# A change to a kernel

A Trainium2 kernel in raw Bass. Each change is traced through the code before it is run; then its result is given, and at the end why.

## The inputs

From the reference program:

~~~python
kernel_name = 'mk_seq_preln_d2_jaxref_r8_7530a3'
~~~

The reference program's inputs, by name, type and shape:

~~~text
L0_attn_h: float32 [4, 1024, 128]
L0_attn_Wqvk: float32 [128, 384]
L0_attn_Wo: float32 [128, 128]
L0_ffn_router_w: float32 [128, 8]
L0_ffn_gate_proj: float32 [8, 128, 352]
L0_ffn_up_proj: float32 [8, 128, 352]
L0_ffn_down_proj: float32 [8, 352, 128]
L1_attn_w_q: float32 [128, 128]
L1_attn_w_k: float32 [128, 32]
L1_attn_w_v: float32 [128, 32]
L1_attn_w_o: float32 [128, 128]
L1_attn_g: float32 [128]
L1_ffn_W1: float32 [128, 512]
L1_ffn_b1: float32 [512]
L1_ffn_quantum_phases: float32 [512]
L1_ffn_quantum_weights_real: float32 [512]
L1_ffn_quantum_weights_imag: float32 [512]
L1_ffn_W2: float32 [512, 128]
L1_ffn_b2: float32 [128]
~~~

## The kernel

This version passes the check below. Parts that the changes do not touch are left out, as marked.

~~~python
from contextlib import ExitStack
import numpy as np
import concourse.bass as bass
from concourse import mybir
F32 = mybir.dt.float32
I32 = mybir.dt.int32
BF16 = mybir.dt.bfloat16
ALU = mybir.AluOpType
ACT = mybir.ActivationFunctionType
AX = mybir.AxisListType.X
P = 128
B, S, D = 4, 1024, 128
H, HD, KV = 16, 8, 4
T = B * S // P
GT = 4
NG = T // GT
GW = GT * P
E, F0 = 8, 352
FCH = [(0, 128), (128, 128), (256, 96)]
F0P = 384
NGRP = 2
GU = NG // NGRP
TILES = (2 * GU * GW + E * (P - 1)) // P
CAP = GU * GW
# ... lines 25 to 31 stand in the diff
RMS_EPS = float(np.finfo(np.float32).eps)
SCALE = 1.0 / float(np.sqrt(D))
MASKED = -1e30
NQ = B * 4
# ... lines 36 to 39 left out
PR = 8
HALF = 512
TWO_PI = 2.0 * np.pi
# ... lines 43 to 47 left out
AT_ONE = 1
class Chain:
    def __init__(self, eng, sem, own_wait=False):
        self.eng, self.sem, self.start, self.n, self.own_wait = eng, sem, 0, 0, own_wait
    def done(self, ins):
        self.n += 1
        ins.then_inc(self.sem, 1)
        self.eng.wait_ge(self.sem, self.start + self.n)
        if self.own_wait:
            self.eng.nop(nofuse=True)
class Heads:
# ... lines 59 to 72 left out
    def order(self, letters):
        out, count, borrowed = [], dict.fromkeys("abpmsctn", 0), []
        for at, letter in enumerate(letters):
# ... lines 76 to 91 left out
            else:
                kind = {"n": "ON", "s": "MC"}[letter]
# ... lines 94 to 101 left out
EARLY = {
    "tensor": [{}, {1: (0, 0), 3: (0, 1), 6: (0, 2), 7: (1, 0), 9: (1, 1)}],
# ... lines 104 to 147 stand in the diff
          W1, b1, phases, w_real, w_imag, W2, b2, rope, out):
    q_parts = [nc.dram_tensor(f"q_parts{l}", (SPL, P, B * S), BF16, kind="Internal").ap() for l in range(2)]
    k_parts = [nc.dram_tensor(f"k_parts{l}", (SPL, r, B * S), BF16, kind="Internal").ap()
               for l, r in enumerate((P, KV * HD))]
    dispatch = [nc.dram_tensor(f"dispatch{g}", ((E + 1) * CAP, ROW), F32, kind="Internal").ap() for g in range(NGRP)]
# ... lines 153 to 155 left out
    with ExitStack() as ctx:
        def sb(name, shape, dt=F32):
            return ctx.enter_context(nc.sbuf_tensor(name, shape, dt))
        def sem(name):
            return ctx.enter_context(nc.semaphore(name))
# ... lines 161 to 163 left out
        Q = sb("Q", [P, SLOTS, 4, S], BF16)
        K = sb("K", [P, SLOTS, 4, S], BF16)
        V = sb("V", [P, SLOTS, 8, 4 * (HD + 1)])
        probs = sb("probs", [P, PR, HALF])
# ... lines 168 to 173 left out
        spare = Q[:, :, :, :].rearrange("p s j n -> p (s j n)").bitcast(F32)
        hT_all = spare[:, 0:B * S]
        def part(at, *dims):
            n = int(np.prod(dims))
            flat = spare[:, at:at + n]
            if len(dims) == 3:
# ... lines 180 to 189 stand in the diff
        hid, arg, turns = (spare_k[:, n * FC * GW:(n + 1) * FC * GW].rearrange("p (c n) -> p c n", c=FC)
                           for n in range(3))
# ... lines 192 to 239 left out
        exped = sb("exped", [P, 2, GT, E])
        rank = sb("rank", [P, GU, GT, E])
# ... lines 242 to 248 left out
        mv_r = sb("mv_r", [P, NG, GT, 2])
# ... lines 250 to 254 left out
        index = sb("index", [P, GU, 2, GT], I32)
# ... lines 256 to 258 left out
        t_expert = sb("t_expert", [P, TILES])
# ... lines 260 to 263 left out
        expert_of = sb("expert_of", [P, NGRP, TILES], I32)
        skip = sb("skip", [P, NGRP, TILES], I32)
        meta = sb("meta", [P, TS, 2])
        target = sb("target", [P, TS], I32)
        lower = sb("lower", [P, E, E])
        rc = sb("rc", [P, GT, E])
        r1 = sb("r1", [P, GT])
        r2 = sb("r2", [P, GT])
# ... lines 272 to 282 left out
        ps = ctx.enter_context(nc.psum_tensor("ps", [P, 8, 512], F32))
# ... lines 284 to 288 left out
        x_in = [sem(f"x_in{b}") for b in range(B)]
        wqvk_in, w_in = sem("wqvk_in"), sem("w_in")
        consts, k_ones = sem("consts"), sem("k_ones")
        rstd_first = sem("rstd_first")
        vec, pool_own = sem("vector_own"), sem("gpsimd_own")
# ... lines 294 to 299 left out
        s = [{n: sem(f"{n}{l}") for n in names} for l in range(2)]
        for l in range(2):
            s[l]["parts_written"] = [sem(f"parts_written{l}_{half}") for half in range(2)]
        loaded = [[sem(f"loaded{l}_{k}") for k in range(SLOTS)] for l in range(2)]
        pre = {n: sem("pre_" + n) for n in
               ("turned", "copied", "small", "small_read", "stats", "rstd", "normed", "exped", "picked", "indexed",
                "tables")}
        scattered = [sem(f"scattered{v}") for v in range(GU)]
# ... lines 308 to 314 stand in the diff
              ("attn_staged", "a_turned", "a_ready", "wo_out", "added", "stats", "rstd", "normed", "turned", "h_ready",
               "hidden", "arg", "hid", "turns", "reduced", "sine", "mixed", "relu", "y_out", "y_ready", "stored")}
        theta = {n: sem("theta_" + n) for n in ("reduced", "sines")}
# ... lines 318 to 334 left out
        def _(sp):
            for b in range(B):
                tiles = slice(b * BT, (b + 1) * BT)
                sp.dma_start(x[:, tiles, :], x_dram[:, tiles, :]).then_inc(x_in[b], 16)
            for semaphore in starting:
                sp.sem_inc(semaphore, 1)
            sp.sem_inc(ff["y_out"], FC)
            def load_tile(g, t):
                n = TILES * g + t
                k = n % TS
                if t == 0:
                    sp.wait_ge(pre["tables"], g + 1)
                    for v in range(GU):
                        sp.wait_ge(scattered[v], 16 * 2 * GT * (g + 1))
                if n >= TS:
                    sp.wait_ge(ex["turned"], n - TS + 1)
                    sp.wait_ge(ex["y_ready"], n - TS + 1)
                    sp.wait_ge(ex["target"], n - TS + 1)
                row = sp.value_load(row_of[0:1, g, t:t + 1], min_val=0, max_val=(E + 1) * CAP - P)
                expert = sp.value_load(expert_of[0:1, g, t:t + 1], min_val=0, max_val=E - 1)
                sp.dma_start(x_tile[:, k, :], dispatch[g][bass.ds(row, P), 0:D]).then_inc(tile_in[k], 16)
                sp.dma_start(meta[:, k, :], dispatch[g][bass.ds(row, P), bass.ds(expert * 2 + D, 2)])\
                    .then_inc(tile_in[k], 16)
            def load_back(u):
# ... lines 359 to 366 stand in the diff
                sp.dma_start(y_in[:, par, :, :, :], tokens_of[:, u * GT:(u + 1) * GT, :, :]).then_inc(y_loaded[par], 16)
            for l in range(2):
                sl = s[l]
                def load(b, q):
                    for a in range(SPL):
                        heads = q_parts[l][a, :, bass.ts(b, S)].rearrange("(h i) n -> i h n", i=HD)
                        heads = heads[:, 4 * q:4 * q + 4, :] if l == 0 else heads[:, q:H:KV, :]
                        for r in range(SPL):
                            row = (a * SPL + r) * HD
                            sp.dma_start(Q[row:row + HD, q, :, :], heads).then_inc(loaded[l][q], 16)
                            keys = k_parts[l][r, :, bass.ts(b, S)].rearrange("(h i) n -> i h n", i=HD)
                            keys = keys[:, 4 * q:4 * q + 4, :] if l == 0 else keys[:, q:q + 1, :]
                            sp.dma_start(K[row:row + HD, q, 0:keys.shape[1], :], keys).then_inc(loaded[l][q], 16)
                    w = (HD + 1) * (4 if l == 0 else 1)
                    sp.dma_start(V[:, q, :, 0:w], v1[:, bass.ts(b, 8), w * q:w * q + w]).then_inc(loaded[l][q], 16)
                def negmax_rows(q, g):
                    sp.wait_ge(sl["negmaxT_ready"], g + 1)
                    sp.dma_start(Q[CROSS:KROWS, q, :, :].rearrange("c j (i n) -> c (j i) n", n=P),
                                 negmaxT[:, :]).then_inc(sl["negmax_rows"], 16)
                sp.wait_ge(k_ones, 2)
                sp.wait_ge(sl["v_taken"], 2 + AT_ONE)
                for half in range(2):
                    sp.wait_ge(sl["parts_written"][half], 32)
                for q in range(2):
                    load(0, q)
                sp.wait_ge(sl["v_taken"], NG + AT_ONE)
# ... lines 393 to 420 left out
        def _(pool):
# ... lines 422 to 450 left out
            def inverse(ready, done, u, tmp=rtmp[:, :], var=mv[:, :, 1], to=rstd[:, :]):
                pool.wait_ge(ready, u + 1)
# ... lines 453 to 479 stand in the diff
                for b in range(B):
                    pool.wait_ge(s[0]["stats_ready"], b + 1)
# ... lines 482 to 486 left out
            def inverse_rms(u):
                pool.wait_ge(s[1]["stats_ready"], u + 1)
                apart(pool)
                var = mv1[:, :, 1]
                own.done(pool.tensor_scalar(rtmp1[:, :], var, LN_EPS, 1.0, ALU.add, ALU.mult))
                own.done(pool.tensor_tensor(rms[:, :], rtmp1[:, :], power[:, :], ALU.pow))
                own.done(pool.tensor_tensor(rtmp1[:, :], var, rms[:, :], ALU.mult))
                own.done(pool.tensor_tensor(rtmp1[:, :], rtmp1[:, :], rms[:, :], ALU.mult))
                own.done(pool.tensor_scalar(rtmp1[:, :], rtmp1[:, :], RMS_EPS, 1.0, ALU.add, ALU.mult))
                own.done(pool.tensor_tensor(rtmp1[:, :], rtmp1[:, :], power[:, :], ALU.pow))
                own.done(pool.tensor_tensor(rstd_all[:, bass.ts(u, GT)], rms[:, :], rtmp1[:, :], ALU.mult))
                pool.sem_inc(s[1]["rstd_ready"], 1)
            def write_parts(l):
                sl = s[l]
                rows_k = P if l == 0 else KV * HD
# ... lines 502 to 507 stand in the diff
                        pool.dma_start(k_parts[l][:, :, bass.ts(u, GW)].rearrange("c p n -> p c n"),
                                       parts[0:rows_k, half, 1, :, :]).then_inc(sl["parts_written"][half], 16)
# ... lines 510 to 515 left out
            for n in range(NGRP * (E + 1) * CAP // (FILL * P)):
                g, c = n % NGRP, n // NGRP
                pool.wait_ge(s[0]["attn_done"], n + 1 + AT_ONE)
                place_of = dispatch[g][c * FILL * P:(c + 1) * FILL * P, :].rearrange("(p r) w -> p (r w)", p=P)
                pool.dma_start(place_of, some).then_inc(filled, 16)
            pool.wait_ge(filled, 16 * NGRP * (E + 1) * CAP // (FILL * P))
            for step in range(LAST):
                route(0, step)
            pool.wait_ge(s[0]["attn_done"], 2 * NQ + AT_ONE)
# ... lines 525 to 527 left out
            for g in range(NGRP):
                for t in range(TILES):
                    if g == 0:
                        route(1, t)
                    elif t in TAKE:
                        inverse_rms(TAKE.index(t))
                    if g or t >= 2:
# ... lines 535 to 542 stand in the diff
                apart(pool)
                own.done(pool.tensor_scalar(turns[:, c, :], arg[:, c, :], 1.0, ROUND, ALU.mult, ALU.add))
                pool.tensor_scalar(turns[:, c, :], turns[:, c, :], -ROUND, 1.0,
                                   ALU.add, ALU.mult).then_inc(ff["turns"], 1)
            def add_b2(u):
                pool.wait_ge(ff["stored"], 16 * u + AT_ONE)
# ... lines 549 to 568 left out
        def _(pe):
            def turn(src, bank, done):
                for k in range(GT):
                    last = pe.transpose(ps[:, bank, k * P:(k + 1) * P], src[:, k, :], ident[:, :])
                last.then_inc(done, 1)
            def project(l):
# ... lines 575 to 581 left out
                def turned(u, half):
# ... lines 583 to 609 left out
            def attention(l):
                sl, hd = s[l], LAYERS[l]
                G, nB = hd.G, 4 * hd.G
                rows = HD + 1
# ... lines 614 to 692 left out
                def batch(b, final):
                    for q in range(4):
# ... lines 695 to 697 left out
                        for ev in hd.events:
# ... lines 699 to 714 left out
                            elif ev[0] == "PV":
                                pv(g, q, ev[1])
                                if final and q == 3 and l == 0:
                                    pe.wait_ge(sl["max_done"], 32 * NQ)
                                    route(0, ev[1])
                                elif final and q == 3 and ev[1] in EARLY["tensor"][l]:
                                    pe.wait_ge(sl["max_done"], 32 * NQ)
                                    ff_prepare(*EARLY["tensor"][l][ev[1]], early=True)
                            elif ev[0] == "MT" and more_1:
                                free(ev[2], g)
                                pe.wait_ge(sl["attn_done"], 2 * g + ev[3] + AT_ONE)
                                negmax_turn(g + 1, turn_bank(ev[2]))
                            elif ev[0] == "OT":
                                free(ev[2], g)
                                pe.wait_ge(sl["attn_done"], 2 * g + ev[1] + AT_ONE)
                                pe.wait_ge(sl["negmaxT_ready"], g + 1 + (ev[3] if more_1 else 0))
                                out_turn(g, ev[1], turn_bank(ev[2]))
                pe.wait_ge(sl["rest_done"] if l == 0 else sl["qk_sb"], 2 * NG + AT_ONE)
                pe.wait_ge(sl["v_taken"], NG + AT_ONE)
# ... lines 734 to 736 left out
                pe.wait_ge(sl["attn_done"], 2 * NQ + AT_ONE)
            def route(g, step):
# ... lines 739 to 760 stand in the diff
                    elif kind == "PF":
                        v = u % GU
                        pe.wait_ge(pre["picked"], u + 1)
# ... lines 764 to 769 left out
                    last.then_inc(pre["small"], 1)
            def turn_tile(n):
                k = n % TS
                pe.wait_ge(tile_in[k], 32 * (n // TS + 1))
                if n >= 1:
                    pe.wait_ge(ex["h_ready"], n)
# ... lines 776 to 793 stand in the diff
                    pe.wait_ge(ex["mul"], n - 1)
                pe.matmul(ps[:, 2 + par, 0:F0], hT_tile[:, par, :],
                          wu[:, bass.ds(expert, 1), :].rearrange("p a f -> p (a f)"),
                          start=True, stop=True).then_inc(ex["up"], 1)
            def turn_acts(n):
                pe.wait_ge(ex["mul"], n + 1)
                if n >= 1:
                    pe.wait_ge(ex["act_ready"], n)
# ... lines 802 to 810 stand in the diff
                    pe.wait_ge(ex["y_ready"], n)
                for c, (f, w) in enumerate(FCH):
                    last = pe.matmul(ps[:, 5, P:2 * P], actsT[0:w, n % 2, c, :],
                                     wd[0:w, c, bass.ds(expert, 1), :].rearrange("p a d -> p (a d)"),
                                     start=(c == 0), stop=(c == len(FCH) - 1))
# ... lines 816 to 837 stand in the diff
                    pe.wait_ge(ff["attn_staged"], u + 1)
# ... lines 839 to 859 left out
            def ff_out(u, c):
                pe.wait_ge(ff["relu"], FC * u + c + 1)
                if c == 0:
                    pe.wait_ge(ff["y_ready"], u + AT_ONE)
# ... lines 864 to 905 left out
        def _(act):
# ... lines 907 to 911 left out
            def project(l):
                sl = s[l]
                nh = H if l == 0 else KV
                rows = (P, P if l == 0 else KV * HD)
# ... lines 916 to 925 left out
                def body(v, half, more):
# ... lines 927 to 929 left out
                    for n in range(2):
# ... lines 931 to 934 left out
                        else:
                            act.wait_ge(sl["qk_sb"], 2 * u + n + 1 + AT_ONE)
                            src = qk32[0:r, n, :]
                        act.activation(parts[0:r, half, n, 0, :], src, ACT.Copy).then_inc(sl["hi_done"], 1)
                    act.wait_ge(sl["v_out"], u + 1)
                    act.activation(v1[:, bass.ts(u, GT), 0:nh * (HD + 1)]
                                   .rearrange("p t (h i) -> p t h i", i=HD + 1)[:, :, :, 0:HD],
                                   ps[:, 4 * half + 3, 0:GT * nh * HD].rearrange("p (t h i) -> p t h i", t=GT, i=HD),
                                   ACT.Copy).then_inc(sl["v_taken"], 1)
                    for n in range(2):
                        r = rows[n]
                        act.wait_ge(sl["rest_done"], 2 * u + n + 1 + AT_ONE)
                        act.activation(parts[0:r, half, n, 1, :], rest[0:r, n, :], ACT.Copy)\
                            .then_inc(sl["mid_done"], 1)
                    if more:
# ... lines 950 to 955 stand in the diff
                    for half in range(2):
# ... lines 957 to 959 left out
            def attention(l):
                sl, hd = s[l], LAYERS[l]
                G, nB = hd.G, 4 * hd.G
                def negmax_copy(g, bank):
# ... lines 964 to 966 left out
                    act.activation(negmaxT[:, :], ps[0:SPL * 32, bank, 0:P // 2].bitcast(BF16),
                                   ACT.Copy).then_inc(sl["negmaxT_ready"], 1)
                negmax_copy(0, turn_bank(1))
                def batch(b, final):
                    for q in range(4):
                        g = 4 * b + q
                        for ev in hd.events:
                            if ev[0] == "B":
# ... lines 975 to 980 left out
                                act.activation(probs[:, (4 * m + j) % PR, c:HALF], ps[:, B_BANKS[(4 * m + j) % 3], c:HALF],
                                               ACT.Exp, scale=SCALE).then_inc(sl["exp_done"], 1)
# ... lines 983 to 995 left out
            def route(g, step):
# ... lines 997 to 1011 stand in the diff
                act.wait_ge(ex["turned"], n + 1)
# ... lines 1013 to 1016 left out
            def gate_tile(n):
                act.wait_ge(ex["gate"], n + 1)
                if n >= 2:
# ... lines 1020 to 1031 stand in the diff
                for n in range(NGRP * TILES):
                    if n >= 3:
# ... lines 1034 to 1045 left out
            def ff_prepare(u, stage, early=False):
                first, third = (1, 1) if early else (0, 7)
                if stage == 0:
                    act.wait_ge(ff["a_turned"], u + 1 + AT_ONE)
                    act.activation(aT[:, :], ps[:, first, :], ACT.Copy).then_inc(ff["a_ready"], 1)
                else:
                    act.wait_ge(ff["turned"], u + 1)
                    act.activation(hT_all[:, bass.ts(u, GW)], ps[:, third, :], ACT.Copy).then_inc(ff["h_ready"], 1)
# ... lines 1054 to 1061 left out
            def hidden(u, c):
# ... lines 1063 to 1065 left out
                act.activation(arg[:, c, :], ps[:, 2 + c, :], ACT.Identity, bias=argb[:, c:c + 1],
                               scale=0.1 / TWO_PI).then_inc(ff["arg"], 1)
# ... lines 1068 to 1099 left out
        def _(dve):
# ... lines 1101 to 1139 left out
            def project(l):
                sl = s[l]
                rows = (P, P if l == 0 else KV * HD)
# ... lines 1143 to 1164 left out
                def body(u, half, more):
                    src = [ps[0:rows[n], 4 * half + 1 + n, :] for n in range(2)]
                    if l == 1:
                        for n, out_sem in enumerate(("q_out", "k_out")):
                            dve.wait_ge(sl[out_sem], u + 1)
                            dve.wait_ge(sl["rest_done"], 2 * u + AT_ONE)
                            dve.tensor_tensor(qk32[0:rows[n], n, :], src[n], ropeT[0:rows[n], half * GW:(half + 1) * GW],
                                              ALU.mult).then_inc(sl["qk_sb"], 1)
# ... lines 1173 to 1175 left out
                    dve.wait_ge(sl["split_done"], 2 * u + AT_ONE)
# ... lines 1177 to 1180 left out
                    for n in range(2):
                        dve.wait_ge(sl["mid_done"], 2 * u + n + 1)
                        dve.tensor_tensor(parts[0:rows[n], half, n, 2, :], rest[0:rows[n], n, :],
                                          parts[0:rows[n], half, n, 1, :], ALU.subtract).then_inc(sl["split_done"], 1)
# ... lines 1185 to 1188 left out
                norm(1)
                if l == 0:
# ... lines 1191 to 1196 stand in the diff
            def attention(l):
                sl, hd = s[l], LAYERS[l]
                def row_max(quad, j, i, par):
# ... lines 1200 to 1214 left out
                def normalise_out(g, b, q, h, bank):
                    dve.wait_ge(sl["o_turned"], 2 * g + h + 1 + AT_ONE)
# ... lines 1217 to 1228 left out
                def batch(b, final):
                    for q in range(4):
                        g = 4 * b + q
                        more_1, more_2 = not (final and q == 3), not (final and q >= 2)
                        for ev in hd.events:
# ... lines 1234 to 1243 left out
                            elif ev[0] == "PV" and final and q == 3 and ev[1] in EARLY["vector"][l]:
                                dve.wait_ge(sl["attn_done"], 2 * 4 + AT_ONE)
# ... lines 1246 to 1251 left out
            def over_e(a):
                return a.unsqueeze(2).broadcast_to([P, GT, E])
# ... lines 1254 to 1256 left out
            def add_out(u, n, second):
                dve.wait_ge(pre["small"], n + 1)
                xs = x[:, u * GT:(u + 1) * GT, :]
                tell(dve.tensor_tensor(xs, xs, ps[:, second, :].rearrange("p (t d) -> p t d", t=GT), ALU.add),
                     pre["small_read"], n + 1)
                statistics(u, pre["stats"], mv_r[:, u, :, :])
            def norm_rows(u):
# ... lines 1264 to 1272 stand in the diff
                dve.wait_ge(pre["small"], n + 1)
                lg = ps[:, second, 0:GT * E].rearrange("p (t e) -> p t e", t=GT)
                own.done(dve.tensor_reduce(r1[:, :], lg, AX, ALU.max))
                if u >= 2:
# ... lines 1277 to 1286 stand in the diff
                mine = rc[:, :, :].unsqueeze(3).broadcast_to([P, GT, E, E])
                other = rc[:, :, :].unsqueeze(2).broadcast_to([P, GT, E, E])
                dve.tensor_tensor(cmp1[:, :, :, :], other, mine, ALU.is_gt)
# ... lines 1290 to 1304 stand in the diff
                    own.done(dve.tensor_copy(count[:, v, 0, :], count[:, v - 1, GT, :]))
                for k in range(GT):
                    last = dve.tensor_tensor(count[:, v, k + 1, :], count[:, v, k, :], picked[:, v, k, :], ALU.add)
                    if k + 1 < GT:
                        own.done(last)
                tell(last, pre["picked"], u + 1)
# ... lines 1311 to 1316 stand in the diff
                for choice in range(2):
                    own.done(dve.scalar_tensor_tensor(chosen[:, choice, :, :], rank[:, v, :, :], float(choice),
# ... lines 1319 to 1329 stand in the diff
                own.done(dve.tensor_scalar(tiles_of[:, :], tiles_of[:, :], ROUND, None, ALU.add))
                own.done(dve.tensor_scalar(tiles_of[:, :], tiles_of[:, :], ROUND, None, ALU.subtract))
                own.done(dve.tensor_tensor(pick_e[:, 0:E, :], upto[:, :, :],
                                           tiles_of[:, :].unsqueeze(1).broadcast_to([P, E, E]), ALU.mult))
# ... lines 1334 to 1340 stand in the diff
                own.done(dve.tensor_scalar(t_first[:, :], t_first[:, :], float(P), None, ALU.mult))
                dve.scalar_tensor_tensor(row_of[:, g, :], t_expert[:, :], float(CAP), t_first[:, :], ALU.mult, ALU.add)
                own.done(dve.tensor_tensor(pick_e[:, :, :], over_t(e_iota[:, :]), over_tile(t_expert[:, :]), ALU.is_equal))
                own.done(dve.tensor_tensor(pick_e[:, :, :], pick_e[:, :, :], over_t(total[:, :]), ALU.mult))
                own.done(dve.tensor_reduce(t_count[:, :], pick_e[:, :, :], AX, ALU.add))
                own.done(dve.scalar_tensor_tensor(t_row[:, :], t_first[:, :], p_iota[:, 0:1], t_count[:, :],
                                                  ALU.add, ALU.is_ge))
                dve.tensor_scalar(skip[:, g, :], t_row[:, :], SKIP, None, ALU.mult).then_inc(pre["tables"], 1)
# ... lines 1349 to 1367 stand in the diff
                dve.wait_ge(ex["up"], n + 1)
                if n >= 2:
# ... lines 1370 to 1377 left out
                    .then_inc(ex["act_ready"], 1)
            def aim(n):
# ... lines 1380 to 1386 stand in the diff
                par = u % 2
                xs = x[:, u * GT:(u + 1) * GT, :]
                dve.wait_ge(y_loaded[par], 16 * (u // 2 + 1))
                own.done(dve.tensor_tensor(xs, xs, y_in[:, par, :, 0, :], ALU.add))
                tell(dve.tensor_tensor(xs, xs, y_in[:, par, :, 1, :], ALU.add), y_taken, u + 1)
                statistics_rms(u)
            def experts():
                for n in range(NGRP * TILES):
# ... lines 1395 to 1404 left out
                        phases_terms()
                    if t == SINES + 6:
# ... lines 1407 to 1414 stand in the diff
                for k in range(GT):
                    last = dve.bn_stats(stats[:, k, :], x[:, u * GT + k, :])
# ... lines 1417 to 1421 left out
                dve.tensor_copy(mv_all[:, bass.ts(u, GT), :], mv1[:, :, :]).then_inc(s[1]["stats_ready"], 1)
            def ff_prepare(u, stage, early=False):
                second = 3 if early else 1
                if stage == 0:
                    dve.wait_ge(ff["a_turned"], u + AT_ONE)
                    dve.tensor_copy(tokens[:, :, :], attn[:, bass.ts(u, GT), :]).then_inc(ff["attn_staged"], 1)
# ... lines 1428 to 1432 left out
                else:
                    dve.wait_ge(ff["stats"], u + 1)
                    if not isinstance(u, int) or u > 0:
                        dve.wait_ge(ff["turned"], u)
# ... lines 1437 to 1492 left out
def kernel(**inputs):
# ... lines 1494 to 1497 left out
    for name, a in [(n, inputs[n]) for n in _INS] + [("rope", rope_table())]:
# ... lines 1499 to 1501 left out
        args.append(nc.dram_tensor(f"in_{name}_dram", a.shape, mybir.dt.from_np(a.dtype), kind="ExternalInput").ap())
# ... lines 1503 to 1506 left out
~~~

## The check

Each version is built for the chip and then run in the instruction-level simulator with its race detector on. The run must end, and the outputs must be finite and agree with the reference within bounds. A version can fail by a data race, a semaphore race, a deadlock, NaN or inf, wrong values, a read of memory that it has not written, or a refusal by the build. The simulator fills memory that was never written with NaN and refuses most reads of bytes that still belong to an earlier tile.

## Change 1, to the kernel above

~~~diff
--- before.py
+++ after.py
@@ -25,7 +25,8 @@
 ROW = D + 2 * E
 SKIP = float(2 ** 30)
 FILL = 16
-TS = 4
+TS = 8
+YS = 4
 F1 = 512
 FC = F1 // P
 LN_EPS = 1e-5
@@ -104,44 +105,41 @@
     "vector": [{}, {0: (0, 0), 3: (0, 1), 5: (0, 2), 6: (1, 0), 9: (1, 1), 11: (1, 2)}],
     "scalar": [{}, {2: (0, 0), 7: (0, 1), 8: (1, 0)}],
 }
-def steps(offsets, every, group, end):
-    table = {}
-    for v in range(GU):
-        for kind, offset in offsets:
-            table.setdefault(every * v + offset, []).append((kind, group * GU + v))
-    if end:
-        table.setdefault(end[1], []).append((end[0], group))
+def steps(table, offsets, starts):
+    for kind, offset in offsets:
+        for u, start in starts.items():
+            table.setdefault(start + offset, []).append((kind, u))
     return table
+FIRST = {0: 0, 1: 1, 2: 2, 3: 3, 4: 8, 5: 9}
+LATE = {6: 0, 7: 4}
 ROUTE = {
-    "tensor": [steps([("T2", 5), ("WO", 2), ("T1", 0), ("LG", 6), ("PF", 9)], 1, 0, ("TOT", 13)),
-               steps([("T2", 5), ("WO", 2), ("T1", 1), ("LG", 6), ("PF", 10)], 3, 1, ("TOT", 21))],
-    "vector": [steps([("NORM", 4), ("ADD", 2), ("SH", 6), ("RK", 8), ("IDX", 9)], 1, 0, ("TAB", 14)),
-               steps([("NORM", 4), ("ADD", 2), ("SH", 6), ("RK", 8), ("IDX", 10)], 3, 1, ("TAB", 22))],
-    "scalar": [steps([("CP2", 6), ("CP1", 1), ("EX", 7)], 1, 0, None),
-               steps([("CP2", 5), ("CP1", 1), ("EX", 7)], 3, 1, None)],
-    "gpsimd": [steps([("RS", 2), ("SC", 10)], 1, 0, None), steps([("RS", 2), ("SC", 10)], 3, 1, None)],
+    "tensor": [steps({13: [("TOT", 0)]}, [("WO", 2), ("T2", 5), ("T1", 0), ("LG", 6), ("PF", 9)], FIRST),
+               steps({20: [("TOT", 1)]}, [("T1", 1), ("WO", 2), ("T2", 6), ("LG", 7), ("PF", 12)], LATE)],
+    "vector": [steps({13: [("TA", 0), ("TB", 0)]}, [("ADD", 2), ("NORM", 4), ("SH", 6), ("RA", 8), ("RB", 8), ("RC", 8), ("IDX", 9)], FIRST),
+               steps({21: [("TA", 1)], 22: [("TB", 1)]},
+                     [("ADD", 3), ("NORM", 5), ("SH", 8), ("RA", 9), ("RB", 10), ("RC", 11), ("IDX", 13)], LATE)],
+    "scalar": [steps({}, [("CP2", 6), ("CP1", 1), ("EX", 7)], FIRST),
+               steps({}, [("CP1", 1), ("CP2", 6), ("EX", 8)], LATE)],
+    "gpsimd": [steps({}, [("RS", 2), ("SA", 10), ("SB", 10)], FIRST),
+               steps({1: [("SA", 4)], 3: [("SB", 4)], 5: [("SA", 5)], 7: [("SB", 5)], 14: [("SA", 6)], 16: [("SB", 6)],
+                      19: [("SA", 7)], 21: [("SB", 7)]}, [("RS", 3)], LATE)],
 }
-LAST = 24
-SINES = 24
-BACK, TAKE = (5, 8, 11, 14), (8, 11, 14, 17)
+for step, found in ROUTE["gpsimd"][0].items():
+    ROUTE["gpsimd"][0][step] = [(kind, u) for kind, u in found if kind == "RS" or u < GU]
+LAST = 26
+SINES = 26
+BACK, TAKE = (10, 13, 16, 19), (13, 16, 19, 22)
 def numbers(engine, kinds):
-    tables, n = [], 0
-    for g in range(NGRP):
-        table = {}
-        for step in sorted(ROUTE[engine][g]):
-            for ev in ROUTE[engine][g][step]:
-                if ev[0] in kinds:
-                    table[ev], n = n, n + 1
-        tables.append(table)
-    return tables
+    order = [ev for table in ROUTE[engine] for step in sorted(table) for ev in table[step] if ev[0] in kinds]
+    return {ev: n for n, ev in enumerate(order)}
 TURNS = numbers("tensor", ("T1", "T2"))
 SMALL = numbers("tensor", ("WO", "LG", "PF", "TOT"))
-READS = numbers("vector", ("ADD", "SH", "IDX", "TAB"))
+READS = numbers("vector", ("ADD", "SH", "IDX", "TA"))
 COPIES = numbers("scalar", ("CP1", "CP2"))
-for g in range(NGRP):
-    assert [n for n in SMALL[g].values()] == [n for n in READS[g].values()]
-    assert [({"WO": "ADD", "LG": "SH", "PF": "IDX", "TOT": "TAB"}[k], u) for k, u in SMALL[g]] == list(READS[g])
-    assert [({"T1": "CP1", "T2": "CP2"}[k], u) for k, u in TURNS[g]] == list(COPIES[g])
+assert [({"WO": "ADD", "LG": "SH", "PF": "IDX", "TOT": "TA"}[k], u) for k, u in SMALL] == list(READS)
+assert [({"T1": "CP1", "T2": "CP2"}[k], u) for k, u in TURNS] == list(COPIES)
+EARLY_TURNS = len(FIRST) * 2
+EARLY_SMALL = len(FIRST) * 3 + 1
 LAYERS = [Heads(True, ORDERS[0]), Heads(False, ORDERS[1])]
 QUAD_LOADS = 2 * SPL * SPL + 1
 def build(nc, h_in, Wqvk, Wo0, router_w, gate_proj, up_proj, down_proj, w_q, w_k, w_v, w_o, g_rms,
@@ -180,10 +178,11 @@
                 return flat.rearrange("p (a b c) -> p a b c", a=dims[0], b=dims[1])
             return flat.rearrange("p (a b) -> p a b", a=dims[0])
         y_in = spare[:, 0:4 * GW].rearrange("p (a t k d) -> p a t k d", a=2, t=GT, k=2)
-        rows = part(0, GU, GT, ROW)
+        rows = [part(0, GU, GT, ROW), probs[:, :, :].rearrange("p s n -> p (s n)")[:, 0:GU * GT * ROW]
+                .rearrange("p (a b c) -> p a b c", a=GU, b=GT)]
         gated, acts, hT_tile = part(2304, 2, F0), part(3008, 2, F0P), part(3776, 2, P)
         actsT = part(5248, 2, len(FCH), P)
-        x_tile, y_tile = part(6144, TS, P), part(6656, TS, P)
+        x_tile, y_tile = part(6144, TS, P), part(4096, YS, P)
         done_e, pick_e = part(7168, TILES, E), part(7168 + TILES * E, TILES, E)
         act1 = spare[:, B * S:B * S + FC * GW].rearrange("p (c n) -> p c n", c=FC)
         spare_k = K[:, :, :, :].rearrange("p s j n -> p (s j n)").bitcast(F32)
@@ -308,7 +307,7 @@
         ex = {n: sem("ex_" + n) for n in
               ("turned", "h_ready", "gate", "up", "silu", "mul", "act_turned", "act_ready", "down", "y_ready", "target", "padded")}
         tile_in = [sem(f"tile_in{k}") for k in range(TS)]
-        tile_out = [sem(f"tile_out{k}") for k in range(TS)]
+        tile_out = [sem(f"tile_out{k}") for k in range(YS)]
         y_loaded = [sem(f"y_loaded{par}") for par in range(2)]
         y_taken, filled = sem("y_taken"), sem("filled")
         ff = {n: sem("ff_" + n) for n in
@@ -359,8 +358,8 @@
                 par = u % 2
                 if u % GU == 0:
                     last = TILES * (u // GU + 1)
-                    for k in range(TS):
-                        sp.wait_ge(tile_out[k], 16 * len(range(k, last, TS)))
+                    for k in range(YS):
+                        sp.wait_ge(tile_out[k], 16 * len(range(k, last, YS)))
                 if u >= 2:
                     sp.wait_ge(y_taken, u - 1)
                 tokens_of = returned.rearrange("(t p k) d -> p t k d", p=P, k=2)
@@ -453,27 +452,26 @@
                 apart(pool)
                 own.done(pool.tensor_scalar(tmp, var, LN_EPS, 1.0, ALU.add, ALU.mult))
                 pool.tensor_tensor(to, tmp, power[:, :], ALU.pow).then_inc(done, 1)
-            def scatter_rows(u):
+            def scatter_rows(u, choice):
                 v = u % GU
                 pool.wait_ge(pre["indexed"], u + 1)
                 apart(pool)
-                for choice in range(2):
-                    for k in range(GT):
-                        at = bass.IndirectOffsetOnAxis(ap=index[:, v, choice, k:k + 1], axis=0)
-                        pool.indirect_dma_start(dispatch[u // GU][:, :], at, rows[:, v, k, :], None)\
-                            .then_inc(scattered[v], 16)
+                for k in range(GT):
+                    at = bass.IndirectOffsetOnAxis(ap=index[:, v, choice, k:k + 1], axis=0)
+                    pool.indirect_dma_start(dispatch[u // GU][:, :], at, rows[u // GU][:, v, k, :], None)\
+                        .then_inc(scattered[v], 16)
             def route(g, step):
                 for kind, u in ROUTE["gpsimd"][g].get(step, ()):
                     if kind == "RS":
                         inverse(pre["stats"], pre["rstd"], u, rtmp_r[:, u, :], mv_r[:, u, :, 1], rstd_r[:, u, :])
                     else:
-                        scatter_rows(u)
+                        scatter_rows(u, 0 if kind == "SA" else 1)
             def scatter_tile(n):
-                k = n % TS
+                k = n % YS
                 pool.wait_ge(ex["y_ready"], n + 1)
                 pool.wait_ge(ex["target"], n + 1)
                 apart(pool)
-                at = bass.IndirectOffsetOnAxis(ap=target[:, k:k + 1], axis=0)
+                at = bass.IndirectOffsetOnAxis(ap=target[:, n % TS:n % TS + 1], axis=0)
                 pool.indirect_dma_start(returned[:, :], at, y_tile[:, k, :], None,
                                         bounds_check=2 * B * S - 1, oob_is_err=False).then_inc(tile_out[k], 16)
             def inverse_of_batches():
@@ -502,6 +500,8 @@
                 for v in range(NG // 2):
                     for half in range(2):
                         u = 2 * v + half
+                        if l == 1 and len(TAKE) + u < NG:
+                            inverse_rms(len(TAKE) + u)
                         pool.wait_ge(sl["split_done"], 2 * u + 2 + AT_ONE)
                         pool.dma_start(q_parts[l][:, :, bass.ts(u, GW)].rearrange("c p n -> p c n"),
                                        parts[:, half, 0, :, :]).then_inc(sl["parts_written"][half], 16)
@@ -535,8 +535,6 @@
                         scatter_tile(TILES * g + t - 2)
             for n in range(NGRP * TILES - 2, NGRP * TILES):
                 scatter_tile(n)
-            for u in range(len(TAKE), NG):
-                inverse_rms(u)
             write_parts(1)
             def turn_counts(u, c):
                 pool.wait_ge(ff["arg"], FC * u + c + 1 + AT_ONE)
@@ -739,22 +737,22 @@
                 first, second = ((1, 3), (6, 7))[g]
                 for kind, u in ROUTE["tensor"][g].get(step, ()):
                     if kind in ("T1", "T2"):
-                        pe.wait_ge(pre["copied"], TURNS[g][kind, u])
+                        pe.wait_ge(pre["copied"], TURNS[kind, u])
                         if kind == "T1":
                             pe.wait_ge(s[0]["attn_done"], 2 * 4 * (u // 2 + 1) + AT_ONE)
                             turn(attn[:, u * GT:(u + 1) * GT, :], first, pre["turned"])
                         else:
                             pe.wait_ge(pre["normed"], u + 1)
-                            turn(rows[:, u % GU, :, 0:D], first, pre["turned"])
+                            turn(rows[u // GU][:, u % GU, :, 0:D], first, pre["turned"])
                         continue
-                    pe.wait_ge(pre["small_read"], SMALL[g][kind, u])
+                    pe.wait_ge(pre["small_read"], SMALL[kind, u])
                     if kind == "WO":
-                        pe.wait_ge(pre["copied"], TURNS[g]["T1", u] + 1)
+                        pe.wait_ge(pre["copied"], TURNS["T1", u] + 1)
                         for k in range(GT):
                             last = pe.matmul(ps[:, second, k * D:(k + 1) * D], aT[:, k * P:(k + 1) * P], wo0[:, :],
                                              start=True, stop=True)
                     elif kind == "LG":
-                        pe.wait_ge(pre["copied"], TURNS[g]["T2", u] + 1)
+                        pe.wait_ge(pre["copied"], TURNS["T2", u] + 1)
                         for k in range(GT):
                             last = pe.matmul(ps[:, second, k * E:(k + 1) * E], hT[:, k * P:(k + 1) * P], wr[:, :],
                                              start=True, stop=True)
@@ -776,18 +774,18 @@
                 if n >= 4:
                     pe.wait_ge(ex["y_ready"], n - 3)
                 pe.transpose(ps[:, 5, 0:P], x_tile[:, k, :], ident[:, :]).then_inc(ex["turned"], 1)
-            def gate_tile(n):
+            def expert_for(n):
                 g, t = n // TILES, n % TILES
-                par = n % 2
                 if t == 0:
                     pe.wait_ge(pre["tables"], g + 1)
-                expert = pe.value_load(expert_of[0:1, g, t:t + 1], min_val=0, max_val=E - 1)
+                return pe.value_load(expert_of[0:1, g, t:t + 1], min_val=0, max_val=E - 1)
+            def gate_tile(n, expert):
+                par = n % 2
                 pe.wait_ge(ex["h_ready"], n + 1)
                 if n >= 2:
                     pe.wait_ge(ex["silu"], n - 1)
                 pe.matmul(ps[:, par, 0:F0], hT_tile[:, par, :], wg[:, bass.ds(expert, 1), :].rearrange("p a f -> p (a f)"),
                           start=True, stop=True).then_inc(ex["gate"], 1)
-                return expert
             def up_tile(n, expert):
                 par = n % 2
                 if n >= 2:
@@ -802,9 +800,7 @@
                 for c in range(len(FCH)):
                     last = pe.transpose(ps[:, 4, c * P:(c + 1) * P], acts[:, n % 2, c * P:(c + 1) * P], ident[:, :])
                 last.then_inc(ex["act_turned"], 1)
-            def down_tile(n):
-                g, t = n // TILES, n % TILES
-                expert = pe.value_load(expert_of[0:1, g, t:t + 1], min_val=0, max_val=E - 1)
+            def down_tile(n, expert):
                 pe.wait_ge(ex["act_ready"], n + 1)
                 pe.wait_ge(ex["h_ready"], min(n + 4, NGRP * TILES))
                 if n >= 1:
@@ -816,22 +812,27 @@
                 last.then_inc(ex["down"], 1)
             def experts():
                 pe.wait_ge(ex["padded"], 1)
+                pe.wait_ge(pre["copied"], EARLY_TURNS)
+                pe.wait_ge(pre["small_read"], EARLY_SMALL)
                 turn_tile(0)
-                for n in range(NGRP * TILES):
-                    expert = gate_tile(n)
-                    if n + 1 < NGRP * TILES:
+                last = NGRP * TILES
+                expert = {0: expert_for(0)}
+                for n in range(last):
+                    gate_tile(n, expert[n])
+                    if n + 1 < last:
                         turn_tile(n + 1)
-                    up_tile(n, expert)
+                    up_tile(n, expert[n])
+                    if n + 1 < last:
+                        expert[n + 1] = expert_for(n + 1)
                     if n >= 1:
                         turn_acts(n - 1)
                     if n >= 2:
-                        down_tile(n - 2)
+                        down_tile(n - 2, expert.pop(n - 2))
                     if n < TILES:
                         route(1, n)
-                n = NGRP * TILES
-                turn_acts(n - 1)
-                down_tile(n - 2)
-                down_tile(n - 1)
+                turn_acts(last - 1)
+                down_tile(last - 2, expert[last - 2])
+                down_tile(last - 1, expert[last - 1])
             def ff_prepare(u, stage, early=False):
                 first, second, third = (1, 3, 1) if early else (0, 1, 7)
                 if stage == 0:
@@ -950,6 +951,9 @@
                         input_of(u + 2, half)
                 for half in range(2):
                     input_of(half, half)
+                if l == 1:
+                    for k in range(YS):
+                        act.wait_ge(tile_out[k], 16 * len(range(k, NGRP * TILES, YS)))
                 for half in range(2):
                     body(0, half, True)
                 for v in range(NG // 2 - 2):
@@ -997,15 +1001,15 @@
                 first = (1, 6)[g]
                 for kind, u in ROUTE["scalar"][g].get(step, ()):
                     if kind == "EX":
-                        act.wait_ge(pre["small_read"], READS[g]["SH", u] + 1)
+                        act.wait_ge(pre["small_read"], READS["SH", u] + 1)
                         if u >= 2:
                             act.wait_ge(pre["picked"], u - 1)
                         act.activation(exped[:, u % 2, :, :], shifted[:, u % 2, :, :], ACT.Exp).then_inc(pre["exped"], 1)
                         continue
-                    act.wait_ge(pre["turned"], COPIES[g][kind, u] + 1)
+                    act.wait_ge(pre["turned"], COPIES[kind, u] + 1)
                     if u >= 1:
                         before = {"CP1": "WO", "CP2": "LG"}[kind], u - 1
-                        act.wait_ge(pre["small"], SMALL[(u - 1) // GU][before] + 1)
+                        act.wait_ge(pre["small"], SMALL[before] + 1)
                     act.activation((aT if kind == "CP1" else hT)[:, :], ps[:, first, :], ACT.Copy)\
                         .then_inc(pre["copied"], 1)
             def take_tile(n):
@@ -1020,12 +1024,12 @@
                     act.wait_ge(ex["mul"], n - 1)
                 act.activation(gated[:, n % 2, :], ps[:, n % 2, 0:F0], ACT.Silu).then_inc(ex["silu"], 1)
             def weigh_tile(n):
-                k = n % TS
+                k = n % YS
                 act.wait_ge(ex["down"], n + 1)
-                act.wait_ge(tile_in[k], 32 * (n // TS + 1))
-                if n >= TS:
-                    act.wait_ge(tile_out[k], 16 * (n // TS))
-                act.activation(y_tile[:, k, :], ps[:, 5, P:2 * P], ACT.Copy, scale=meta[:, k, 1:2])\
+                act.wait_ge(tile_in[n % TS], 32 * (n // TS + 1))
+                if n >= YS:
+                    act.wait_ge(tile_out[k], 16 * (n // YS))
+                act.activation(y_tile[:, k, :], ps[:, 5, P:2 * P], ACT.Copy, scale=meta[:, n % TS, 1:2])\
                     .then_inc(ex["y_ready"], 1)
             def experts():
                 take_tile(0)
@@ -1191,6 +1195,8 @@
                     dve.wait_ge(sl["rstd_ready"], B - 1 + AT_ONE)
                 for v in range(NG // 2 - 1):
                     for half in range(2):
+                        if l == 1 and len(TAKE) + 2 * v + half < NG:
+                            combine(len(TAKE) + 2 * v + half)
                         body(2 * v + half, half, True)
                 for half in range(2):
                     body(NG - 2 + half, half, False)
@@ -1264,9 +1270,9 @@
                 v = u % GU
                 dve.wait_ge(pre["rstd"], u + 1)
                 if u >= GU:
-                    dve.wait_ge(scattered[v], 16 * 2 * GT)
+                    dve.wait_ge(s[0]["attn_done"], 2 * NQ + AT_ONE)
                 for k in range(GT):
-                    last = dve.tensor_scalar(rows[:, v, k, 0:D], x[:, u * GT + k, :], mv_r[:, u, k, 0:1],
+                    last = dve.tensor_scalar(rows[u // GU][:, v, k, 0:D], x[:, u * GT + k, :], mv_r[:, u, k, 0:1],
                                              rstd_r[:, u, k:k + 1], ALU.subtract, ALU.mult)
                 last.then_inc(pre["normed"], 1)
             def shift_logits(u, n, second):
@@ -1277,10 +1283,10 @@
                     dve.wait_ge(pre["exped"], u - 1)
                 tell(dve.tensor_tensor(shifted[:, u % 2, :, :], lg, over_e(r1[:, :]), ALU.subtract),
                      pre["small_read"], n + 1)
-            def rank_experts(u):
-                par, v = u % 2, u % GU
+            def compare_experts(u):
+                par = u % 2
                 dve.wait_ge(pre["exped"], u + 1)
-                probs_e, ranks = exped[:, par, :, :], rank[:, v, :, :]
+                probs_e = exped[:, par, :, :]
                 own.done(dve.tensor_reduce(r1[:, :], probs_e, AX, ALU.add))
                 own.done(dve.reciprocal(r2[:, :], r1[:, :]))
                 own.done(dve.tensor_tensor(rc[:, :, :], probs_e, over_e(r2[:, :]), ALU.mult))
@@ -1290,15 +1296,20 @@
                 own.done(dve.tensor_tensor(cmp2[:, :, :, :], other, mine, ALU.is_equal))
                 own.done(dve.tensor_tensor(cmp2[:, :, :, :], cmp2[:, :, :, :],
                                            lower[:, :, :].unsqueeze(1).broadcast_to([P, GT, E, E]), ALU.mult))
+            def rank_experts(u):
+                v = u % GU
+                ranks = rank[:, v, :, :]
                 own.done(dve.tensor_tensor(cmp1[:, :, :, :], cmp1[:, :, :, :], cmp2[:, :, :, :], ALU.add))
                 own.done(dve.tensor_reduce(ranks, cmp1[:, :, :, :], AX, ALU.add))
                 dve.tensor_scalar(picked[:, v, :, :], ranks, 2.0, None, ALU.is_lt)
                 tokens_of = token2[:, u * GT:(u + 1) * GT].unsqueeze(2).broadcast_to([P, GT, E])
-                dve.tensor_tensor(rows[:, v, :, D::2].bitcast(I32), ranks, tokens_of, ALU.add)
+                dve.tensor_tensor(rows[u // GU][:, v, :, D::2].bitcast(I32), ranks, tokens_of, ALU.add)
                 own.done(dve.scalar_tensor_tensor(rc[:, :, :], ranks, 2.0, rc[:, :, :], ALU.is_lt, ALU.mult))
                 own.done(dve.tensor_reduce(r1[:, :], rc[:, :, :], AX, ALU.add))
                 own.done(dve.reciprocal(r2[:, :], r1[:, :]))
-                dve.tensor_tensor(rows[:, v, :, D + 1::2], rc[:, :, :], over_e(r2[:, :]), ALU.mult)
+                dve.tensor_tensor(rows[u // GU][:, v, :, D + 1::2], rc[:, :, :], over_e(r2[:, :]), ALU.mult)
+            def count_picks(u):
+                v = u % GU
                 if v == 0:
                     own.done(dve.memset(count[:, v, 0, :], 0.0))
                 else:
@@ -1311,6 +1322,8 @@
             def place_rows(u, n, second):
                 v = u % GU
                 dve.wait_ge(pre["small"], n + 1)
+                if u >= GU:
+                    dve.wait_ge(scattered[v], 16 * 2 * GT)
                 before = ps[:, second, 0:GT * E].rearrange("p (t e) -> p t e", t=GT)
                 tell(dve.tensor_tensor(place[:, :, :], before, e_base[:, :].unsqueeze(1).broadcast_to([P, GT, E]), ALU.add),
                      pre["small_read"], n + 1)
@@ -1319,11 +1332,11 @@
                                                       place[:, :, :], ALU.is_equal, ALU.mult))
                 own.done(dve.tensor_reduce(index_f[:, :, :], chosen[:, :, :, :], AX, ALU.add))
                 dve.tensor_copy(index[:, v, :, :], index_f[:, :, :]).then_inc(pre["indexed"], 1)
-            def tile_table(g, n, second):
-                def over_t(a):
-                    return a.unsqueeze(1).broadcast_to([P, TILES, E])
-                def over_tile(a):
-                    return a.unsqueeze(2).broadcast_to([P, TILES, E])
+            def over_t(a):
+                return a.unsqueeze(1).broadcast_to([P, TILES, E])
+            def over_tile(a):
+                return a.unsqueeze(2).broadcast_to([P, TILES, E])
+            def tile_experts(g, n, second):
                 dve.wait_ge(pre["small"], n + 1)
                 tell(dve.tensor_copy(total[:, :], ps[:, second, 0:E]), pre["small_read"], n + 1)
                 own.done(dve.tensor_scalar(tiles_of[:, :], total[:, :], P / 2 - 0.5, 1.0 / P, ALU.add, ALU.mult))
@@ -1334,7 +1347,8 @@
                 own.done(dve.tensor_reduce(tiles_to[:, :], pick_e[:, 0:E, :], AX, ALU.add))
                 own.done(dve.tensor_tensor(done_e[:, :, :], over_tile(t_iota[:, :]), over_t(tiles_to[:, :]), ALU.is_ge))
                 own.done(dve.tensor_reduce(t_expert[:, :], done_e[:, :, :], AX, ALU.add))
-                dve.tensor_scalar(expert_of[:, g, :], t_expert[:, :], float(E - 1), None, ALU.min)
+                own.done(dve.tensor_scalar(expert_of[:, g, :], t_expert[:, :], float(E - 1), None, ALU.min))
+            def tile_rows(g):
                 own.done(dve.tensor_tensor(pick_e[:, :, :], done_e[:, :, :], over_t(tiles_of[:, :]), ALU.mult))
                 own.done(dve.tensor_reduce(t_first[:, :], pick_e[:, :, :], AX, ALU.add))
                 own.done(dve.tensor_tensor(t_first[:, :], t_iota[:, :], t_first[:, :], ALU.subtract))
@@ -1349,19 +1363,25 @@
             def route(g, step):
                 second = (3, 7)[g]
                 for kind, u in ROUTE["vector"][g].get(step, ()):
-                    n = READS[g].get((kind, u))
+                    n = READS.get((kind, u))
                     if kind == "ADD":
                         add_out(u, n, second)
                     elif kind == "NORM":
                         norm_rows(u)
                     elif kind == "SH":
                         shift_logits(u, n, second)
-                    elif kind == "RK":
+                    elif kind == "RA":
+                        compare_experts(u)
+                    elif kind == "RB":
                         rank_experts(u)
+                    elif kind == "RC":
+                        count_picks(u)
                     elif kind == "IDX":
                         place_rows(u, n, second)
+                    elif kind == "TA":
+                        tile_experts(u, n, second)
                     else:
-                        tile_table(g, n, second)
+                        tile_rows(u)
             def multiply(n):
                 par = n % 2
                 dve.wait_ge(ex["silu"], n + 1)
@@ -1380,7 +1400,7 @@
                 g, t, k = n // TILES, n % TILES, n % TS
                 dve.wait_ge(tile_in[k], 32 * (n // TS + 1))
                 if n >= TS:
-                    dve.wait_ge(tile_out[k], 16 * (n // TS))
+                    dve.wait_ge(tile_out[n % YS], 16 * (len(range(n % YS, n - TS + 1, YS))))
                 dve.tensor_tensor(target[:, k:k + 1], meta[:, k, 0:1].bitcast(I32), skip[:, g, t:t + 1], ALU.bitwise_or)\
                     .then_inc(ex["target"], 1)
             def combine(u):
@@ -1407,8 +1427,6 @@
                         phases_coefficient()
                 take_acts(NGRP * TILES - 1)
                 aim(NGRP * TILES - 1)
-                for u in range(len(TAKE), NG):
-                    combine(u)
             def statistics_rms(u):
                 dve.wait_ge(s[1]["rstd_ready"], u + AT_ONE)
                 apart(dve)
~~~

### Trace

1. The diff, in order.
- `TS` 4→8, new `YS` = 4.
- `steps`, `FIRST`, `LATE`, `ROUTE`, `LAST`, `BACK`, `TAKE` and `numbers` are rebuilt, so u = 4, 5 route early and u = 6, 7 inside the expert loop.
- `rows` becomes two buffers (spare 0 and `probs`). `y_tile` moves to spare 4096, and `x_tile` grows to 6144..7168.
- `tile_out` has YS entries, and the waits in `load_back`, `weigh_tile` and `aim` and the slot in `scatter_tile` follow.
- The scatter is split into SA and SB.
- `inverse_rms(4..7)` moves into `write_parts(1)`, and `combine(4..7)` into `project(1)` on Vector.
- PE gains `expert_for` and waits on `copied` and `small_read` before the experts.
- Scalar waits on `tile_out` in `project(1)`.
- `norm_rows` waits on `attn_done`, and `place_rows` on `scattered`.
- Ranking and the tile table are split into parts.

2. Do the asserts hold?
- SMALL runs WO0@2, WO1@3, WO2@4, WO3@5, LG0@6, LG1@7, LG2@8, LG3 and PF0@9, WO4 and PF1@10, WO5 and PF2@11, PF3@12, TOT@13, LG4@14, LG5@15, PF4@17, PF5@18.
- READS has ADD, SH, IDX and TA at the same steps, and at 9 it lists SH3 before IDX0.
- Late SMALL is WO6, WO7, LG6, LG7, PF6, PF7, TOT at 2, 6, 7, 11, 12, 16, 20. READS has 3, 7, 8, 12, 13, 17, 21, the same order.
- TURNS at 8 is T2 3 then T1 4, and COPIES at 9 is CP2 3 then CP1 4. The asserts pass.
- `EARLY_TURNS` = 12 and `EARLY_SMALL` = 19 match the early event counts, so banks 1 and 3 are read before gate and up use them.

3. Space in spare: rows[0] is 0..2304, gated 2304..3008, acts 3008..3776, hT_tile 3776..4032, y_tile 4096..4608, actsT 5248..6016, x_tile 6144..7168, and done_e starts at 7168. These are disjoint. rows[1] takes 2304 of the 4096 floats of `probs`.

4. Can rows[1] meet attention? NORM 4 waits `attn_done` 2*NQ+1 = 33, so every PV has finished reading `probs`. The metadata writes for u=4 come later, at step 16. PE takes T2 4 at step 13. `EARLY` names PV numbers up to 11. The exact PV count is in left-out lines, so the placement of step 13 after attention cannot be fully shown.

5. Reuse of small buffers.
- `index` v=0: IDX 4 waits `scattered[0]` 128, the eight scatters of u=0, which Pool issues at step 10.
- `count` and `picked` for u=4 are written at step 16. TOT for group 0 is read at 13 (TA), so they are free.
- RA6@9, RB6@10 and RC6@11 precede SH7@12 and RA7@13, so `cmp1`, `rc` and `r1` survive between the parts.
- TA1@21 and TB1@22 share `tiles_of` and `done_e`, which no route event touches between.

6. Tile slots.
- n=8: `load_tile` waits for turned, y_ready and target ≥ 1.
- `aim(8)` waits `tile_out[0]` ≥ 16*len(range(0,1,4)) = 16. `aim(12)` waits ≥ 32, which covers tile 4, the last user of target slot 4.
- `weigh_tile(4)` waits `tile_out[0]` ≥ 16 before reusing y_tile slot 0.
- TILES is 39. `load_back(0)` waits 160, 160, 160, 144, and tile 39 can be scattered only after `tile_out[3]` reached 144, so the wait is not met by a foreign increment.

7. Does Pool stall the loop? RS6@3 follows `scatter_tile(0)`, whose tile PE takes down at n=2, while T2 6 is at n=6. RS7@7 needs ADD7@7, and T2 7 is at 10. No cycle appears.

8. The moved `combine`. Vector in `project(1)` now runs combine(4), body(0), combine(5), body(1), combine(6), body(2), combine(7), body(3). Pool runs `inverse_rms(4+u)` before waiting for `split_done` 2u+3. combine(5) waits `rstd_ready` ≥ 6 with the starting one, and inverse_rms(4) supplies it. The printed lines show no cycle. The internal waits of `norm` are left out.

9. `combine(u)` reads `y_in[:, par]`, and `y_in` is `spare[:, 0:4*GW]`, floats 0..2047 of `Q`. One Q slot is 4*1024 bf16 = 2048 floats, so `y_in` is exactly Q slot 0. Who next writes slot 0? SP does, for layer 1, through `load(0, 0)`: `sp.dma_start(Q[row:row + HD, q, :, :], heads)`. Its printed waits are `k_ones` 2, `v_taken` 2+AT_ONE, and `parts_written[half]` 32 for both halves.

10. Does one of these imply combine(6) and combine(7)?
- `parts_written[0]` = 32 comes from the two DMAs of u=0, and `parts_written[1]` = 32 from the two of u=1. The latter wait for `split_done` ≥ 5, which Vector reaches at the end of body(1).
- `v_taken` ≥ 3 means two Scalar bodies, and nothing printed there depends on combine(6).
- `k_ones` carries no printed layer-1 dependence.
- SP's earlier `load_back(7)` waits `y_taken` ≥ 6, that is combine(0) to combine(5).

So combine(6) and combine(7) stand after everything SP has waited for.

11. Is there another closing line? Before the change the combines stood at the end of `experts()`, ahead of `project(1)` on the same engine. The parts of u=0 then implied that all `y_in` reads were finished. The move removes that implication, and no hunk adds a `y_taken` wait before the Q loads. The `load_back` calls are in left-out lines, but they come before these loads on SP. `load_back(7)` also writes floats 1024..2047 of slot 0, and SP does not wait for its completion before the Q load. The Trainium skill's DMA page says two DMAs, even through one engine, are not ordered without waiting on a completion semaphore.

12. By run order: after body(1), Pool issues the u=1 parts DMA, SP wakes, and slot 0 is written while Vector is in combine(6), body(2) or combine(7). combine(7) lies a whole body later, so the overlap is likely even in time, and no semaphore orders it.

13. Scalar's new `tile_out` wait in `project(1)` covers the expert tiles' scatters, not the `y_in` reads, so it does not close step 10.

14. Weighing: schedules, slots and counts agree where printed. The unordered pair is the SP write of Q slot 0 against Vector's reads of `y_in` for u = 6 and 7, and against the loads for u = 6 and 7. The detector is expected to report it before wrong values could be compared.

Verdict before the run: it fails with a data race (chance of passing: 13 in 100).

### Result

The version deadlocked.

~~~text
DeadlockException: Deadlock detected!
simulate(): machine quiescent with 6 timeline(s) still parked — deadlock:
  Core 0: PE waits for ACT, ACT waits for PE.
  Core 0: PE is stuck at I-10893 (EventSemaphore, just before kernel.py:570): pre_copied (Sem176) is 7 and must be >= 8. ACT I-23928 (Activation, kernel.py:1013) would add 1, but comes 3 instructions after I-23924, where ACT is stuck; 8 more instructions would add to it.
  Core 0: ACT is stuck at I-23924 (EventSemaphore, just before kernel.py:985): scoresT0 (Sem131) is 760 and must be >= 761. PE I-10906 (Matmult, kernel.py:651) would add 1, but comes 11 instructions after I-10893, where PE is stuck; 7 more instructions would add to it.
  Core 0: PL is stuck at I-3741 (EventSemaphore, just before kernel.py:453): pre_stats (Sem179) is 4 and must be >= 5. DVE I-29295 (BNStatsAggregate, kernel.py:1136) would add 1, but comes 63 instructions after I-29191, where DVE is stuck; 3 more instructions would add to it.
  Core 0: DVE is stuck at I-29191 (TensorReduce, kernel.py:1281): pre_small (Sem177) is 6 and must be >= 7. PE I-10903 (Matmult, kernel.py:757) would add 1, but comes 9 instructions after I-10893, where PE is stuck; 19 more instructions would add to it.
  Core 0: SP is stuck at I-436 (EventSemaphore, just before kernel.py:352): pre_tables (Sem185) is 0 and must be >= 1. DVE I-29456 (TensorScalarPtr, kernel.py:1362) would add 1, but comes 155 instructions after I-29191, where DVE is stuck; 1 more instruction would add to it.
~~~

## Trying a fix

PE waits for `pre_copied` 8 and has 7. Counting `TURNS`, T1 0 to 3 and T2 0 to 2 take 0 to 6, T2 3 takes 7 and T1 4 takes 8, so this is T1 4. Both turns stand in tensor step 8, because `FIRST` now starts u=4 at 8. The missing copy, CP2 3, stands in scalar step 9. ACT is held before it at `scoresT0` 761, whose matmul PE issues only after step 8. A repair must give each attention step one turn, with the preceding copy no later than that step. Starts 9 and 10 do so: T1 4 pairs with CP2 3 at 9, T1 5 with CP1 4 at 10. Separately, the race of steps 9 and 10 needs `y_taken` to reach `NG` before SP loads layer 1's Q slot 0.

~~~diff
--- before.py
+++ after.py
@@ -111,5 +111,5 @@
             table.setdefault(start + offset, []).append((kind, u))
     return table
-FIRST = {0: 0, 1: 1, 2: 2, 3: 3, 4: 8, 5: 9}
+FIRST = {0: 0, 1: 1, 2: 2, 3: 3, 4: 9, 5: 10}
 LATE = {6: 0, 7: 4}
 ROUTE = {
@@ -385,4 +385,6 @@
                 sp.wait_ge(k_ones, 2)
                 sp.wait_ge(sl["v_taken"], 2 + AT_ONE)
+                if l == 1:
+                    sp.wait_ge(y_taken, NG)
                 for half in range(2):
                     sp.wait_ge(sl["parts_written"][half], 32)
~~~

Every early turn then has its own step, and the asserts still match: WO4 and PF2 share 11, WO5 and PF3 share 12, and the last early event, IDX5, is at 19, below `LAST` 26. The early counts stay 12 and 19. PF2 now needs ADD4 of the same step, as PF0 already needs SH3. The `y_taken` wait closes the slot 0 race without a printed cycle. Left-out attention and projection lines could still hide another fault. Chance of passing: 66 in 100.

The patched version passed the check.

The pass confirms that the deadlock is gone. It does not show that the Q slot 0 race was real, since the patched version has the `y_taken` wait; the patched version was not run on a chip. The patch cures the deadlock and orders the reads of `y_in` before the loads. It was enough to give each attention step one turn, but the run does not show that a repair must: by the printed waits, CP2 3 placed in step 8 with LG2 before T1 4 would also break both cycles. The patch has two side effects: u = 4 and 5 route one step later, and layer 1's first K and V loads and Q slot 1 also wait for combine(7), though `y_in` fills slot 0 alone.

## Why change 1 failed

The deciding rule is the waits in the code: inside attention, a turn cannot wait for a copy that ACT makes one route step later, behind work that needs PE. The old `ROUTE` kept T1 in steps 0 to 3 and T2 in 5 to 8, so no step held two turns.

There is a second cycle, free of attention work. CP2 3 waits for LG2 through `SMALL[before] + 1`, and PE issues LG2 after T1 4 in the same step. Moving the copy alone would not have helped.

For Q slot 0, the rule is that a DMA may overwrite bytes that another engine's compute reads only after a wait or a barrier that implies their last read. Before the change, the combines at the end of Vector's `experts()` gave that order through the parts.

A chip would hang on the deadlock too, since the Trainium skill's page on debugging hangs lists unsatisfiable semaphore waits as a cause. That was not run.

The trace in hindsight. Step 2 is true but stopped short. It noted "TURNS at 8 is T2 3 then T1 4, and COPIES at 9 is CP2 3 then CP1 4" and drew from it only "The asserts pass". Those asserts compare order only, never the step at which each engine acts. That PE could pass step 8 was assumed. Both engines' steps are threaded through attention, where `route(0, ev[1])` on PE sits beside score work that ACT's `ACT.Exp` consumes. The order of events inside PE's step 8 was not followed either.

Step 7 looked for a stall only in Pool's part of the expert loop, and step 14's "schedules, slots and counts agree" was false.

Steps 9, 10 and 12 hold by the printed lines: they named a possible second fault, Q slot 0 loads against late `y_in` reads. The failing run stopped earlier, so the race was never reported. In the patched version SP waits for `y_taken` to reach `NG` first, so its pass neither confirms nor refutes that race. The verdict of a data race was wrong about how this run fails.

To carry over. When a change packs stages more tightly in per-engine step tables interleaved with attention, compute for every event both the count it waits for and the step at which the other engine supplies it. A supplier one step later, behind work that needs the waiting engine, is a deadlock that order-only asserts miss. Also follow what the supplier itself waits for, down to the order of events inside one step.
